# A change to a kernel

A Trainium2 kernel in raw Bass. Each change is traced through the code before it is run; then its result is given, and at the end why.

## The inputs

From the reference program:

~~~python
kernel_name = 'mk_flamingo_gated_d1_seqx_r8_87c24e'
~~~

The reference program's inputs, by name, type and shape:

~~~text
x: float32 [4, 512, 128]
ctx_2048: float32 [4, 77, 256]
mask_BxS2_if0: int32 [4, 77]
g_xattn: float32 [1]
g_ffn: float32 [1]
L0_xattn_W_in: float32 [128, 128]
L0_xattn_b_in: float32 [128]
L0_xattn_g_res: float32 [128]
L0_xattn_g_init: float32 [256]
L0_ffn_norm_gamma: float32 [128]
L0_ffn_slot_norm_gamma: float32 [128]
L0_ffn_slot_embeds: float32 [8, 64, 128]
L0_ffn_w1: float32 [8, 128, 512]
L0_ffn_b1: float32 [8, 512]
L0_ffn_w2: float32 [8, 512, 128]
L0_ffn_b2: float32 [8, 128]
~~~

## The kernel

This version passes the check below. Parts that the changes do not touch are left out, as marked.

~~~python
from contextlib import ExitStack
import numpy as np
import concourse.bass as bass
from concourse import mybir
F32 = mybir.dt.float32
BF16 = mybir.dt.bfloat16
F32R = mybir.dt.float32r
I32 = mybir.dt.int32
ALU = mybir.AluOpType
ACT = mybir.ActivationFunctionType
AX = mybir.AxisListType
P = 128
B, N, D = 4, 512, 128
NT = N // P
PL, DG = 77, 256
E, S = 8, 64
ES = E * S
ET = ES // P
HID = 4 * D
HT = HID // P
BS = B * S
LN_EPS = 1e-5
RMS_EPS = 1e-5
DEPOOL_EPS = 0.001
NORM_FLOOR = 1e-12
VROWS = E * HT + E + 3
V_B2, V_GRES, V_NG, V_SG = E * HT, E * HT + E, E * HT + E + 1, E * HT + E + 2
C_ID = 0
C_DEC = C_ID + P
C_TRI = C_DEC + PL + 1
C_Q = C_TRI + PL
C_BLK = C_Q + 1
C_SEL = C_BLK + B * B
C_ROWS = C_SEL + B
C_GINIT = C_ROWS + D
C_GATES = C_GINIT + D
C_ALL = C_GATES + 2
# ... lines 38 to 52 left out
def flamingo_kernel(nc, x, ctx_in, lens, W_in, b_in, slot_embeds, w1, w2, small, out):
    with ExitStack() as stack:
        def sb(name, shape, dt=F32):
            return stack.enter_context(nc.sbuf_tensor(name, shape, dt))
        def ps(name, shape=(P, 512)):
            return stack.enter_context(nc.psum_tensor(name, list(shape), F32))
        def sem(name):
            return stack.enter_context(nc.semaphore(name))
        cst = sb("cst", [P, C_ALL])
        ident = cst[:, C_ID:C_ID + P]
        x_sb = sb("x_sb", [P, B, N])
        x1 = sb("x1", [P, B, N])
        y_sb = x_sb
        cols = sb("cols", [P, VROWS])
        iota = sb("iota", [PL, N])
        tanh_g = sb("tanh_g", [P, 2])
        gn_gs = sb("gn_gs", [P, 1])
        W_sb = sb("W_sb", [P, D])
        WT = sb("WT", [P, D])
        slot_raw = sb("slot_raw", [P, ET, D])
        slot_sq = sb("slot_sq", [P, D])
        slot_ss = sb("slot_ss", [P, ET])
        slot_n = sb("slot_n", [P, ET, D])
        snT = sb("snT", [P, ES])
        snT_hi = sb("snT_hi", [P, ES], F32R)
        snT_lo = sb("snT_lo", [P, ES], F32R)
        ctx_sb = sb("ctx_sb", [PL, B, DG])
        ctx_sq = sb("ctx_sq", [PL, DG])
        ctx_ss = sb("ctx_ss", [PL, B])
        patch = sb("patch", [PL + 1, B, D])
        depool = sb("depool", [PL + 1, B, D])
        lens_i = sb("lens_i", [PL, B], I32)
        lens_f = sb("lens_f", [PL, B])
        bound_w = sb("bound_w", [PL, B])
        bound = sb("bound", [PL, B])
        hits = sb("hits", [PL, B, N], BF16)
        blk_bf = sb("blk_bf", [PL, B, B], BF16)
        ones_bf = sb("ones_bf", [B, PL + 1], BF16)
        bound_row = sb("bound_row", [B, N])
        cap = sb("cap", [B, N])
        count = sb("count", [B, N])
        plug_blk = sb("plug_blk", [B, B, N], BF16)
        onehot = sb("onehot", [PL + 1, N])
        half_neg = sb("half_neg", [P, NT * B])
        stats1 = sb("stats1", [P, B * NT, 6])
        mv1 = sb("mv1", [P, B * NT, 2])
        var1 = sb("var1", [P, B * NT])
        c1 = sb("c1", [P, B * NT])
        stats2 = sb("stats2", [P, NT, 6])
        mv2 = sb("mv2", [P, NT, 2])
        floor2 = sb("floor2", [P, NT])
# ... lines 104 to 110 left out
        zs = sb("zs", [P, B, NT, D + 1])
        zT_hi = sb("zT_hi", [P, NT, P], F32R)
        zT_lo = sb("zT_lo", [P, NT, P], F32R)
        logits0 = sb("logits0", [P, ES])
        cmax = sb("cmax", [P, ES])
        nmD = sb("nmD", [P, ET])
        nm_rows = sb("nm_rows", [P, ES])
        nmC = sb("nmC", [P, NT])
        sumC = sb("sumC", [P, NT])
        rD = sb("rD", [P, ET])
        rC = sb("rC", [P, B, NT])
        scC = sb("scC", [P, B, NT])
        Dn = sb("Dn", [P, NT, ES])
        C = sb("C", [P, NT, ES])
        CT = sb("CT", [P, B, ET, N])
        slots_sb = sb("slots_sb", [P, ET, D])
        slotsT = sb("slotsT", [P, E, B, S])
        w1_sb = sb("w1_sb", [P, E, HID])
        w2_sb = sb("w2_sb", [P, E, HT, D])
        h = sb("h", [P, 2, HT, BS])
        eoT = sb("eoT", [P, B, ES])
        eo = sb("eo", [P, ET, B, D])
        pL = [ps(f"pL{i}") for i in range(4)]
        pT = [ps(f"pT{i}") for i in range(2)]
        pM = ps("pM")
        pR = ps("pR")
        ld = {k: sem("ld_" + k) for k in ("small", "W", "slots", "ctx", "bin", "lens")}
        ld_x = [sem(f"ld_x{b}") for b in range(B)]
        ld_w = [sem(f"ld_w{e}") for e in range(E)]
        st_y = sem("st_y")
        s_half = sem("s_half")
        s_cap = sem("s_cap")
        s_bf = sem("s_bf")
        s_lensf = sem("s_lensf")
        s_cum = sem("s_cum")
        s_bound = sem("s_bound")
        s_hits = sem("s_hits")
        s_cnt = sem("s_cnt")
        s_plug = sem("s_plug")
        s_count = sem("s_count")
        s_colsp = sem("s_colsp")
        s_cols = sem("s_cols")
# ... lines 153 to 178 left out
        t_out = sem("t_out")
# ... lines 180 to 203 left out
        slotsT_ready = sem("slotsT_ready")
# ... lines 205 to 218 left out
        PER_TURN = NT + 2
        FIRST = 3 + NT
        HALF = NT // 2
        def t_hT(c):
            return FIRST + PER_TURN * (c - 2), 1
        def t_zT(c):
            return FIRST + PER_TURN * (c - 2) + 4, 1
        def t_C(b, i, ahead):
            if i == NT - 1:
                if ahead > 1:
                    return FIRST + PER_TURN * b + 1, 0
                u = FIRST + PER_TURN * (B - 2) + (0 if ahead else NT)
            else:
                if ahead:
                    return FIRST + PER_TURN * (b - 1) + (2, 3, 5)[i], (1, 0, 0)[i]
                u = FIRST + PER_TURN * (b - 1) + 1 + i
            return u, u % 2
        T2 = t_C(B - 1, NT - 1, 0)[0] + 1
        @block.sync
        def _(sp):
            sp.dma_start(x_sb[:, 0, :], x[0].rearrange("(p t) d -> p (t d)", t=NT)).then_inc(ld_x[0], 16)
            sp.dma_start(cst[:], small).then_inc(ld["small"], 16)
            sp.dma_start(W_sb[:], W_in).then_inc(ld["W"], 16)
            sp.dma_start(slot_raw[:], slot_embeds.rearrange("e s d -> (e s) d").rearrange("(j p) d -> p j d", p=P)).then_inc(ld["slots"], 16)
            for b in range(1, B):
                sp.dma_start(x_sb[:, b, :], x[b].rearrange("(p t) d -> p (t d)", t=NT)).then_inc(ld_x[b], 16)
            for e in range(E):
                sp.dma_start(w1_sb[:, e, :], w1[e]).then_inc(ld_w[e], 16)
                sp.dma_start(w2_sb[:, e, :, :], w2[e].rearrange("(j p) d -> p j d", p=P)).then_inc(ld_w[e], 16)
            for b in range(B):
                sp.wait_ge(y_ready, b + 1)
                sp.dma_start(out[b].rearrange("(p t) d -> p (t d)", t=NT), y_sb[:, b, :]).then_inc(st_y, 16)
            sp.wait_ge(st_y, 16 * B)
        @block.gpsimd
        def _(pool):
            nc.gpsimd.memset(half_neg[:], -0.5).then_inc(s_half, 1)
            nc.gpsimd.iota(iota[:], [[1, N]], base=0, channel_multiplier=0,
                           allow_small_or_imprecise_dtypes=True).then_inc(s_iota, 1)
            nc.gpsimd.memset(ms[:], 1.0).then_inc(s_ms, 1)
            nc.gpsimd.memset(ones_bf[:, 0:PL], 1.0).then_inc(s_bf, 1)
            nc.gpsimd.memset(ones_bf[:, PL:], 0.0).then_inc(s_bf, 1)
            pool.wait_ge(ld["lens"], 16)
            nc.gpsimd.tensor_copy(lens_f[:], lens_i[:]).then_inc(s_lensf, 1)
            pool.wait_ge(ld["small"], 16)
            nc.gpsimd.tensor_copy(blk_bf[:], cst[0:PL, C_BLK:C_BLK + B * B].rearrange("p (b c) -> p b c", b=B)).then_inc(s_bf, 1)
            nc.gpsimd.memset(zs[:, :, :, D:], 1.0).then_inc(s_ones, 1)
            def pow_half(dst, src, parts, n):
                return nc.gpsimd.tensor_tensor(dst, src, half_neg[0:parts, 0:n], ALU.pow)
            pool.wait_ge(s_half, 1)
            pool.wait_ge(s_var1, 1)
            pow_half(c1[:, 0:NT], var1[:, 0:NT], P, NT).then_inc(s_c1, 1)
            pool.wait_ge(s_ms0, 1)
            pow_half(rms[0:PL, 0:1], ms[0:PL, 0:1], PL, 1).then_inc(s_rms, 1)
            nc.gpsimd.memset(cap[:], float(PL - 1)).then_inc(s_cap, 1)
            pool.wait_ge(s_msr, 1)
            pow_half(rms[:, 1:], ms[:, 1:], P, B + ET - 1).then_inc(s_rms, 1)
            pool.wait_ge(s_var1, 2)
            pow_half(c1[:, NT:2 * NT], var1[:, NT:2 * NT], P, NT).then_inc(s_c1, 1)
            def second_scale(c):
                pool.wait_ge(var2_ready, c + 1)
                pow_half(c2[:], var2[:], P, NT).then_inc(c2_ready, 1)
            def norm1(c):
                tiles = bass.ds(c * NT, NT)
                mean = mv1[:, tiles, 0:1].broadcast_to([P, NT, D])
                nc.gpsimd.tensor_tensor(z1[:], x_sb[:, c, :].rearrange("p (t d) -> p t d", d=D), mean, ALU.subtract).then_inc(s_centred, 1)
                pool.wait_ge(s_centred, c)
                nc.gpsimd.tensor_tensor(z1[:], z1[:], c1[:, tiles].rearrange("p (t a) -> p t a", a=1).broadcast_to([P, NT, D]), ALU.mult).then_inc(z1_ready, 1)
            def keep_z(c):
                pool.wait_ge(z_ready, c + 1)
                if not isinstance(c, int) or c:
                    pool.wait_ge(zp_ready, c)
                nc.gpsimd.tensor_tensor(zs[:, c, :, 0:D], z[:], zs[:, 0, :, D:].broadcast_to([P, NT, D]), ALU.mult).then_inc(zs_ready, 1)
            def norm2(c):
                pool.wait_ge(zlo_ready, c)
                pool.wait_ge(zs_ready, c)
                pool.wait_ge(mv2_ready, c + 1)
                nc.gpsimd.tensor_tensor(z[:, HALF:, :], x1[:, c, HALF * D:].rearrange("p (t d) -> p t d", d=D),
                                        mv2[:, HALF:, 0:1].broadcast_to([P, NT - HALF, D]), ALU.subtract).then_inc(s_centred2, 1)
                second_scale(c)
                pool.wait_ge(c2_ready, c + 1)
                pool.wait_ge(s_centred2, c)
                nc.gpsimd.tensor_tensor(z[:, HALF:, :], z[:, HALF:, :], c2[:, HALF:].rearrange("p (t a) -> p t a", a=1).broadcast_to([P, NT - HALF, D]),
                                        ALU.mult).then_inc(zp_ready, 1)
            def shift0(b):
                pool.wait_ge(nm_rows_ready, b + 1)
                nc.gpsimd.tensor_tensor(Dn[:, 0, :], logits0[:], nm_rows[:], ALU.add).then_inc(shifted0, 1)
            pool.wait_ge(s_c1, 2)
            norm1(1)
            second_scale(0)
            keep_z(0)
            norm2(1)
            keep_z(1)
            pool.wait_ge(s_var1, 3)
            pow_half(c1[:, 2 * NT:], var1[:, 2 * NT:], P, NT * (B - 2)).then_inc(s_c1, 1)
            pool.wait_ge(s_c1, 3)
            norm1(2)
            def turn(b, more):
                shift0(b)
                norm2(b + 2)
                keep_z(b + 2)
                if more:
                    norm1(b + 3)
            with pool.Fori(0, B - 3) as b:
                turn(b, True)
            turn(B - 3, False)
            shift0(B - 2)
            shift0(B - 1)
        @block.scalar
        def _(act):
            act.dma_start(lens_i[:], lens).then_inc(ld["lens"], 16)
            act.dma_start(ctx_sb[:], ctx_in.rearrange("b p d -> p b d")).then_inc(ld["ctx"], 16)
            act.dma_start(patch[PL:PL + 1, :, :], b_in.rearrange("(a c d) -> a c d", a=1, c=1).broadcast_to([1, B, D])).then_inc(ld["bin"], 16)
            act.wait_ge(ld["ctx"], 16)
            for b in range(B):
                if b:
                    act.wait_ge(s_ctxss, b)
                nc.scalar.activation(ctx_sq[:], ctx_sb[:, b, :], ACT.Square, accum_out=ctx_ss[:, b:b + 1]).then_inc(s_ctxss, 1)
            act.wait_ge(ld["slots"], 16)
            for j in range(ET):
                if j:
                    act.wait_ge(s_slotss, j)
                nc.scalar.activation(slot_sq[:], slot_raw[:, j, :], ACT.Square, accum_out=slot_ss[:, j:j + 1]).then_inc(s_slotss, 1)
            act.wait_ge(ld["small"], 16)
            nc.scalar.activation(tanh_g[:], cst[:, C_GATES:C_GATES + 2], ACT.Tanh).then_inc(s_tanh, 1)
            def copy_out(u, dst, bank):
                act.wait_ge(t_done, u + 1)
                nc.scalar.activation(dst, pT[bank][:].rearrange("p (t q) -> p t q", q=P), ACT.Copy).then_inc(t_out, 1)
            def out_hT(c, use):
                act.wait_ge(a2_done, c)
                copy_out(use[0], hT[:], use[1])
            def out_zT(use):
                copy_out(use[0], zT_hi[:], use[1])
            def exp_C(b, i):
                act.wait_ge(max_done, 4 * b + i + 1)
                nc.scalar.activation(C[:, i, :], pL[i][:], ACT.Exp, bias=nmC[:, i:i + 1], accum_out=sumC[:, i:i + 1]).then_inc(expC_done, 1)
            def exp_D(b, i):
                if i == 0:
                    act.wait_ge(shifted0, b + 1)
                else:
                    act.wait_ge(shifted, (NT - 1) * b + i)
                nc.scalar.activation(Dn[:, i, :], Dn[:, i, :], ACT.Exp).then_inc(expD_done, 1)
            def out_C(b, i, after):
                u, bank = t_C(b, i, after)
                copy_out(u, CT[:, b, :, i * P:(i + 1) * P], bank)
            def keep_logits0(b):
                act.wait_ge(max_done, 4 * b + 1)
                nc.scalar.activation(logits0[:], pL[0][:], ACT.Copy).then_inc(cmax_begun, 1)
            def out_rows(b):
                act.wait_ge(nmT_done, b + 1)
                nc.scalar.activation(nm_rows[:], pR[:], ACT.Copy).then_inc(nm_rows_ready, 1)
            def out_slotsT(b):
                act.wait_ge(slotsT_done, b + 1)
                nc.scalar.activation(slotsT[:, :, b, :], pM[:].rearrange("p (e s) -> p e s", e=E), ACT.Copy,
                                     scale=cols[:, V_NG:V_NG + 1]).then_inc(slotsT_ready, 1)
            def tokens_softmax(c, after):
                exp_C(c, 2)
                out_C(c, 1, after)
                if after:
                    out_zT(t_zT(c + 1))
                exp_C(c, 3)
                out_C(c, 2, after)
            def turn(b, after):
                out_rows(b)
                if after > 1:
                    out_hT(b + 2, t_hT(b + 2))
                out_C(b, NT - 1, after)
                exp_D(b, 0)
                if after:
                    keep_logits0(b + 1)
                    exp_C(b + 1, 0)
                exp_D(b, 1)
                exp_D(b, 2)
                exp_D(b, 3)
                if after:
                    exp_C(b + 1, 1)
                    out_C(b + 1, 0, after - 1)
                    tokens_softmax(b + 1, after - 1)
                out_slotsT(b)
            copy_out(0, hT[:], 0)
            act.wait_ge(s_depp, 1)
            nc.scalar.activation(depool[:, 0, :], pL[3][0:PL + 1, 0:D], ACT.Copy).then_inc(s_dep0, 1)
            act.wait_ge(s_count, 1)
            for b in range(B):
                nc.scalar.activation(plug_blk[:, b, :], count[:], ACT.Relu, scale=cst[0:B, C_SEL + b:C_SEL + b + 1]).then_inc(s_plug, 1)
            out_hT(1, (1, 1))
            act.wait_ge(s_depp, 2)
            nc.scalar.activation(depool[:, 1:, :], pL[3][0:PL + 1, D:].rearrange("p (b d) -> p b d", d=D), ACT.Copy).then_inc(s_dep, 1)
            act.wait_ge(s_gg, 1)
            act.wait_ge(s_snTp, 1)
            nc.scalar.activation(snT[:], pL[2][:], ACT.Copy, scale=gn_gs[:, 0:1]).then_inc(s_snT, 1)
            act.wait_ge(s_snT, 1)
            nc.scalar.activation(snT_hi[:], snT[:], ACT.Copy).then_inc(s_snT, 1)
            out_zT((2, 0))
            keep_logits0(0)
            exp_C(0, 0)
            exp_C(0, 1)
            out_C(0, 0, 2)
            act.wait_ge(s_cols, 1)
            tokens_softmax(0, 2)
            with act.Fori(0, B - 2) as b:
# ... lines 419 to 421 left out
            for e in range(E):
                if e >= 2:
                    act.wait_ge(eoT_done, e - 1)
                for j in range(HT):
                    k = e * HT + j
                    act.wait_ge(h_done, k // 2 + 1)
                    nc.scalar.activation(h[:, e % 2, j, :], pL[(k // 2) % 4][:, (k % 2) * BS:(k % 2 + 1) * BS],
                                         ACT.Gelu, bias=cols[:, k:k + 1]).then_inc(gelu_done, 1)
        @block.vector
        def _(dve):
            steps = [0]
            def step(ins):
                steps[0] += 1
                ins.then_inc(s_dve, 1)
                dve.wait_ge(s_dve, steps[0])
            def mean_var1(b):
                dve.wait_ge(ld_x[b], 16)
                for t in range(NT):
                    last = nc.vector.bn_stats(stats1[:, b * NT + t, :], x_sb[:, b, t * D:(t + 1) * D])
                step(last)
                for t in range(NT):
                    last = nc.vector.bn_aggr(mv1[:, b * NT + t, :], stats1[:, b * NT + t, :])
                step(last)
            def shift_var1(b0, b1_):
                return nc.vector.tensor_scalar(var1[:, b0 * NT:b1_ * NT], mv1[:, b0 * NT:b1_ * NT, 1], 1e-10 / (1 + 1e-5), None, ALU.add)
            def make_onehot(c):
                dve.wait_ge(bc_done, c + 1)
                nc.vector.tensor_scalar(onehot[:], pR[0:PL + 1, :], cst[0:PL + 1, C_Q:C_Q + 1], None, ALU.is_equal).then_inc(onehot_ready, 1)
            def residual1(c):
                dve.wait_ge(a2_done, c + 1)
                nc.vector.scalar_tensor_tensor(x1[:, c, :], pM[:], tanh_g[:, 0:1], x_sb[:, c, :], ALU.mult, ALU.add).then_inc(x1_ready, 1)
            def stats_of_x1(c):
                for t in range(NT):
                    last = nc.vector.bn_stats(stats2[:, t, :], x1[:, c, t * D:(t + 1) * D])
                return last.then_inc(stats2_ready, 1)
            def aggregate():
                for t in range(NT):
                    last = nc.vector.bn_aggr(mv2[:, t, :], stats2[:, t, :])
                last.then_inc(mv2_ready, 1)
            def clamp_var2(c, link):
                dve.wait_ge(mv2_ready, c + 1)
                k = NORM_FLOOR ** 2 / D
                link(nc.vector.tensor_scalar(floor2[:], mv2[:, :, 1], LN_EPS, k, ALU.add, ALU.mult))
                nc.vector.tensor_tensor(var2[:], mv2[:, :, 1], floor2[:], ALU.max).then_inc(var2_ready, 1)
            def zT_rest(use):
                dve.wait_ge(t_out, use[0] + 1)
                nc.vector.tensor_tensor(zT_lo[:].rearrange("d t q -> d (t q)"), pT[use[1]][:],
                                        zT_hi[:].bitcast(F32).rearrange("d t q -> d (t q)"), ALU.subtract).then_inc(zlo_ready, 1)
            def norm2(c, tiles):
                dve.wait_ge(c2_ready, c + 1)
                if not isinstance(c, int) or c:
                    dve.wait_ge(zs_ready, c)
                for t in range(tiles):
                    last = nc.vector.tensor_scalar(z[:, t, :], x1[:, c, t * D:(t + 1) * D], mv2[:, t, 0:1], c2[:, t:t + 1],
                                                   ALU.subtract, ALU.mult)
                return last
            def norm1(c):
                for t in range(NT):
                    last = nc.vector.tensor_scalar(z1[:, t, :], x_sb[:, c, t * D:(t + 1) * D], mv1[:, c * NT + t, 0:1],
                                                   c1[:, bass.ds(c * NT + t, 1)], ALU.subtract, ALU.mult)
                last.then_inc(z1_ready, 1)
            def scale_patches(b0, b1_):
                for b in range(b0, b1_):
                    last = nc.vector.scalar_tensor_tensor(patch[0:PL, b, :], ctx_sb[:, b, 0:D], rms[0:PL, b:b + 1],
                                                          cst[0:PL, C_GINIT:C_GINIT + D], ALU.mult, ALU.mult)
                last.then_inc(s_patch, 1)
            mean_var1(0)
            shift_var1(0, 1).then_inc(s_var1, 1)
            dve.wait_ge(s_cum, 1)
            step(nc.vector.tensor_scalar(bound_w[:], pR[0:PL, 0:B], 1.0, float(N), ALU.is_lt, ALU.mult))
            step(nc.vector.scalar_tensor_tensor(bound[:], pR[0:PL, 0:B], -1.0, bound_w[:], ALU.add, ALU.add))
            dve.wait_ge(s_iota, 1)
            for b in range(B):
                nc.vector.tensor_scalar(hits[:, b, :], iota[:], bound[:, b:b + 1], None, ALU.is_equal).then_inc(s_hits, 1)
            dve.wait_ge(s_ms, 1)
            dve.wait_ge(s_ctxss, 1)
            nc.vector.tensor_scalar(ms[0:PL, 0:1], ctx_ss[:, 0:1], 1.0 / DG, RMS_EPS, ALU.mult, ALU.add).then_inc(s_ms0, 1)
            dve.wait_ge(s_c1, 1)
            norm1(0)
            dve.wait_ge(s_colsp, 1)
            nc.vector.tensor_copy(cols[:], pL[0][:, 0:VROWS]).then_inc(s_cols, 1)
            dve.wait_ge(s_rms, 1)
            scale_patches(0, 1)
            dve.wait_ge(s_cnt, 1)
            step(nc.vector.tensor_scalar(bound_row[:], pR[0:B, :], 1.0, None, ALU.min))
            dve.wait_ge(s_cap, 1)
            nc.vector.tensor_tensor_scan(count[:], bound_row[:], cap[:], -1.0, ALU.add, ALU.min).then_inc(s_count, 1)
            dve.wait_ge(s_cols, 1)
            dve.wait_ge(s_WTp, 1)
            nc.vector.tensor_scalar(WT[:], pL[1][:, 0:D], cols[:, V_GRES:V_GRES + 1], float((1 + 1e-5) ** -0.5), ALU.mult, ALU.mult).then_inc(s_WT, 1)
            dve.wait_ge(s_ctxss, B)
            dve.wait_ge(s_slotss, ET)
            nc.vector.tensor_scalar(ms[0:PL, 1:B], ctx_ss[:, 1:B], 1.0 / DG, RMS_EPS, ALU.mult, ALU.add)
            nc.vector.tensor_scalar(ms[:, B:], slot_ss[:], NORM_FLOOR ** 2, 1.0 / D, ALU.max, ALU.mult).then_inc(s_msr, 1)
            make_onehot(0)
            mean_var1(1)
# ... lines 518 to 520 left out
            for j in range(ET):
                last = nc.vector.tensor_scalar(slot_n[:, j, :], slot_raw[:, j, :], rms[:, B + j:B + j + 1], None, ALU.mult)
            last.then_inc(s_slotn, 1)
            nc.vector.tensor_tensor(gn_gs[:], cols[:, V_NG:V_NG + 1], cols[:, V_SG:V_SG + 1], ALU.mult).then_inc(s_gg, 1)
            dve.wait_ge(s_tanh, 1)
            residual1(0)
# ... lines 527 to 534 left out
            dve.wait_ge(s_snT, 2)
            nc.vector.tensor_tensor(snT_lo[:], snT[:], snT_hi[:].bitcast(F32), ALU.subtract).then_inc(snlo_ready, 1)
            zT_rest((2, 0))
            residual1(1)
# ... lines 539 to 543 left out
            def token_max(b, i):
                dve.wait_ge(logits_done, 4 * b + i + 1)
                return nc.vector.tensor_reduce(nmC[:, i:i + 1], pL[i][:], AX.X, ALU.max, negate=True)
            def slot_max(b, i):
                if i == 1:
                    dve.wait_ge(cmax_begun, b + 1)
                else:
                    dve.wait_ge(max_done, 4 * b + i)
                return nc.vector.tensor_tensor(cmax[:], logits0[:] if i == 1 else cmax[:], pL[i][:], ALU.max).then_inc(max_done, 1)
            def reduce_slot_max(b):
                dve.wait_ge(cmaxT_done, b + 1)
                nc.vector.tensor_reduce(nmD[:], pR[:].rearrange("p (j n) -> p j n", n=P), AX.X, ALU.max, negate=True).then_inc(nm_ready, 1)
            def shift(b, i):
                dve.wait_ge(nm_rows_ready, b + 1)
                nc.vector.tensor_tensor(Dn[:, i, :], pL[i][:], nm_rows[:], ALU.add).then_inc(shifted, 1)
            token_max(0, 0).then_inc(max_done, 1)
            token_max(0, 1)
# ... lines 561 to 571 left out
            LINKS = (1, 1, 2)
            def turn(b, before, after):
                links = [0]
                def link(ins):
                    links[0] += 1
                    ins.then_inc(s_dve, 1)
                    dve.wait_ge(s_dve, before + links[0])
                dve.wait_ge(expC_done, 4 * b + NT)
                nc.vector.reciprocal(rC[:, b, :], sumC[:]).then_inc(rC_ready, 1)
                shift(b, 1)
                if after > 1:
                    make_onehot(b + 2)
                shift(b, 2)
                shift(b, 3)
                if after:
                    token_max(b + 1, 0).then_inc(max_done, 1)
                if after > 1:
                    residual1(b + 2)
                    dve.wait_ge(x1_ready, b + 3)
                if after:
                    token_max(b + 1, 1)
                if after > 1:
                    stats_of_x1(b + 2)
                    dve.wait_ge(stats2_ready, b + 3)
                if after:
                    slot_max(b + 1, 1)
                if after > 1:
                    aggregate()
                    clamp_var2(b + 2, link)
                if after:
                    token_max(b + 1, 2)
                    slot_max(b + 1, 2)
                dve.wait_ge(slots_done, b + 1)
                nc.vector.reciprocal(rD[:, 0:ET - 1], pM[:, 0:(ET - 1) * (D + 1)].rearrange("p (j d) -> p j d", d=D + 1)[:, :, D])
                link(nc.vector.reciprocal(rD[:, ET - 1:], pR[:, D:D + 1]))
                nc.vector.tensor_tensor(slots_sb[:, 0:ET - 1, :], pM[:, 0:(ET - 1) * (D + 1)].rearrange("p (j d) -> p j d", d=D + 1)[:, :, 0:D],
                                        rD[:, 0:ET - 1].rearrange("p (j a) -> p j a", a=1).broadcast_to([P, ET - 1, D]), ALU.mult)
                nc.vector.tensor_scalar(slots_sb[:, ET - 1, :], pR[:, 0:D], rD[:, ET - 1:], None, ALU.mult).then_inc(slots_out, 1)
                if after > 1:
                    norm2(b + 2, HALF).then_inc(z_ready, 1)
                if after:
                    token_max(b + 1, 3)
                    slot_max(b + 1, 3)
                if after > 1:
                    zT_rest(t_zT(b + 2))
                if after:
                    reduce_slot_max(b + 1)
                assert links[0] == LINKS[after], links
            with dve.Fori(0, B - 2) as b:
                turn(b, base + LINKS[2] * b, 2)
            turn(B - 2, base + LINKS[2] * (B - 2), 1)
            turn(B - 1, base + LINKS[2] * (B - 2) + LINKS[1], 0)
            dve.wait_ge(rC_ready, B)
            nc.vector.tensor_scalar(scC[:], rC[:], tanh_g[:, 1:2], None, ALU.mult).then_inc(sc_ready, 1)
            dve.wait_ge(sc_ready, 1)
            def out_eo(i):
                dve.wait_ge(eo_done, i + 1)
                nc.vector.tensor_copy(eo[:, i, :, :], pT[i % 2][:].rearrange("p (b d) -> p b d", b=B)).then_inc(eo_ready, 1)
            for e in range(E):
                if e >= 3 and e % 2:
# ... lines 632 to 634 left out
                nc.vector.tensor_scalar(eoT[:, :, e * S:(e + 1) * S], bank[:, 0:BS].rearrange("p (b s) -> p b s", b=B),
                                        cols[:, V_B2 + e:V_B2 + e + 1], None, ALU.add).then_inc(eoT_ready, 1)
            out_eo(ET - 1)
            for b in range(B):
# ... lines 639 to 644 left out
        def _(pe):
            mm = nc.tensor.matmul
            pe.wait_ge(ld["small"], 16)
            pe.wait_ge(s_lensf, 1)
            mm(pR[0:PL, 0:B], cst[0:PL, C_TRI:C_TRI + PL], lens_f[:], start=True, stop=True).then_inc(s_cum, 1)
            nc.tensor.transpose(pL[0][:, 0:VROWS], cst[0:VROWS, C_ROWS:C_ROWS + D], cst[0:VROWS, C_ID:C_ID + VROWS]).then_inc(s_colsp, 1)
            pe.wait_ge(ld["W"], 16)
            nc.tensor.transpose(pL[1][:, 0:D], W_sb[:], ident).then_inc(s_WTp, 1)
            def transposes(u, bank, srcs, free):
                if free:
                    pe.wait_ge(t_out, u - 1)
                for k, src in enumerate(srcs):
                    last = nc.tensor.transpose(pT[bank][:, k * P:(k + 1) * P], src, ident)
                last.then_inc(t_done, 1)
            def tr_hT(c, use, free=True):
                pe.wait_ge(z1_ready, c + 1)
                transposes(*use, [z1[:, t, :] for t in range(NT)], free)
            def tr_zT(c, use, free=True):
                pe.wait_ge(z_ready, c + 1)
                if not isinstance(c, int) or c:
                    pe.wait_ge(zp_ready, c)
                transposes(*use, [z[:, t, :] for t in range(NT)], free)
            def spread_plug(c):
                mm(pR[0:PL + 1, :], ones_bf[:], plug_blk[:, c, :].rearrange("b (p t) -> b t p", t=NT), start=True, stop=True).then_inc(bc_done, 1)
            def residual_W(c):
                pe.wait_ge(t_out, (t_hT(c) if not isinstance(c, int) or c > 1 else (c, c))[0] + 1)
                for t in range(NT):
                    mm(pM[:, t * D:(t + 1) * D], hT[:, t, :], WT[:], start=(t == 0), stop=False)
            def residual_depool(c):
                pe.wait_ge(onehot_ready, c + 1)
                for t in range(NT):
                    last = mm(pM[:, t * D:(t + 1) * D], onehot[:, t * P:(t + 1) * P], depool[:, c, :], start=False, stop=(t == NT - 1))
                last.then_inc(a2_done, 1)
            def logits(b, i):
                if i and not (isinstance(b, int) and b == 0):
                    pe.wait_ge(shifted, (NT - 1) * (b - 1) + i)
                for n, (a, c) in enumerate(((zT_hi, snT_hi), (zT_lo, snT_hi), (zT_hi, snT_lo))):
                    last = mm(pL[i][:], a[:, i, :], c[:], start=(n == 0), stop=(n == 2))
                last.then_inc(logits_done, 1)
            pe.wait_ge(s_bf, 3)
            for b in range(B):
                pe.wait_ge(s_hits, b + 1)
                last = mm(pR[0:B, :], blk_bf[:, b, :], hits[:, b, :], start=(b == 0), stop=(b == B - 1))
            last.then_inc(s_cnt, 1)
            tr_hT(0, (0, 0), False)
            pe.wait_ge(ld["bin"], 16)
            pe.wait_ge(s_patch, 1)
            mm(pL[3][0:PL + 1, 0:D], cst[0:PL + 1, C_DEC:C_DEC + PL + 1], patch[:, 0, :], start=True, stop=True).then_inc(s_depp, 1)
            pe.wait_ge(s_plug, 1)
            spread_plug(0)
            pe.wait_ge(s_dep0, 1)
# ... lines 696 to 698 left out
            pe.wait_ge(s_patch, 2)
            mm(pL[3][0:PL + 1, D:], cst[0:PL + 1, C_DEC:C_DEC + PL + 1], patch[:, 1:, :].rearrange("p b d -> p (b d)"), start=True, stop=True).then_inc(s_depp, 1)
            pe.wait_ge(s_slotn, 1)
            for j in range(ET):
                last = nc.tensor.transpose(pL[2][:, j * P:(j + 1) * P], slot_n[:, j, :], ident)
            last.then_inc(s_snTp, 1)
            tr_hT(1, (1, 1), False)
            pe.wait_ge(s_plug, B)
            spread_plug(1)
            pe.wait_ge(s_dep, 1)
# ... lines 709 to 713 left out
            def tr_C(b, i, after):
                pe.wait_ge(expC_done, 4 * b + i + 1)
                transposes(*t_C(b, i, after), [C[:, i, j * P:(j + 1) * P] for j in range(ET)], True)
            def tr_cmax(b):
                pe.wait_ge(max_done, 4 * b + NT)
                for j in range(ET):
                    last = nc.tensor.transpose(pR[:, j * P:(j + 1) * P], cmax[:, j * P:(j + 1) * P], ident)
                last.then_inc(cmaxT_done, 1)
            def tr_nm(b):
                pe.wait_ge(nm_ready, b + 1)
                for j in range(ET):
                    last = nc.tensor.transpose(pR[:, j * P:(j + 1) * P], nmD[:, j:j + 1].broadcast_to([P, P]), ident)
                last.then_inc(nmT_done, 1)
            def maxima_and_C(c, after, between):
                tr_C(c, 1, after)
                if after:
                    tr_zT(c + 1, t_zT(c + 1))
                between()
                tr_cmax(c)
                tr_C(c, 2, after)
                if after:
                    pe.wait_ge(zlo_ready, c + 2)
                    logits(c + 1, 0)
                tr_nm(c)
# ... lines 738 to 743 left out
            def turn(b, after):
                def slots(t):
                    pe.wait_ge(expD_done, 4 * b + t + 1)
                    for j in range(ET):
                        dst = pM[:, j * (D + 1):(j + 1) * (D + 1)] if j < ET - 1 else pR[:, 0:D + 1]
                        last = mm(dst, Dn[:, t, j * P:(j + 1) * P], zs[:, b, t, :],
                                  start=(t == 0 and j in (0, ET - 1)), stop=(t == NT - 1 and j >= ET - 2))
                    return last
                def tr_slots():
                    pe.wait_ge(slots_out, b + 1)
                    for j in range(ET):
                        last = nc.tensor.transpose(pM[:, j * P:(j + 1) * P], slots_sb[:, j, :], ident)
                    last.then_inc(slotsT_done, 1)
                if after > 1:
                    tr_hT(b + 2, t_hT(b + 2))
                tr_C(b, NT - 1, after)
                if after > 1:
                    pe.wait_ge(nm_rows_ready, b + 1)
                    spread_plug(b + 2)
                    residual_W(b + 2)
                if after:
                    logits(b + 1, 1)
                if after > 1:
                    residual_depool(b + 2)
                if after:
                    logits(b + 1, 2)
                    logits(b + 1, 3)
                pe.wait_ge(zs_ready, b + 1)
                if after > 1:
                    pe.wait_ge(x1_ready, b + 3)
                else:
                    pe.wait_ge(slotsT_ready, b)
                slots(0)
                slots(1)
                slots(2)
                slots(3).then_inc(slots_done, 1)
                if after:
                    tr_C(b + 1, 0, after - 1)
                    maxima_and_C(b + 1, after - 1, tr_slots)
                else:
                    tr_slots()
            with pe.Fori(0, B - 2) as b:
                turn(b, 2)
            turn(B - 2, 1)
            turn(B - 1, 0)
            def hidden(e):
                pe.wait_ge(ld_w[e], 32)
                for j in range(HT):
                    k = e * HT + j
                    if k % 2 == 0 and k >= 8:
                        pe.wait_ge(gelu_done, k - 6)
                    last = mm(pL[(k // 2) % 4][:, (k % 2) * BS:(k % 2 + 1) * BS], w1_sb[:, e, j * P:(j + 1) * P],
                              slotsT[:, e, :, :].rearrange("d b s -> d (b s)"), start=True, stop=True)
                    if k % 2:
                        last.then_inc(h_done, 1)
            def down(e):
                pe.wait_ge(gelu_done, HT * (e + 1))
                bank = pM if e % 2 == 0 else pR
                if e >= 2:
                    pe.wait_ge(eoT_ready, e - 1)
                for j in range(HT):
                    last = mm(bank[:, 0:BS], w2_sb[:, e, j, :], h[:, e % 2, j, :], start=(j == 0), stop=(j == HT - 1))
                last.then_inc(eoT_done, 1)
            def tr_eo(i):
                pe.wait_ge(eoT_ready, 2 * i + 2)
                if i >= 2:
                    pe.wait_ge(eo_ready, i - 1)
                for b in range(B):
                    last = nc.tensor.transpose(pT[i % 2][:, b * P:(b + 1) * P], eoT[:, b, i * P:(i + 1) * P], ident)
                last.then_inc(eo_done, 1)
            pe.wait_ge(slotsT_ready, B)
            hidden(0)
            pe.wait_ge(t_out, T2)
            for e in range(E):
                if e + 1 < E:
                    hidden(e + 1)
                if e >= 2 and e % 2 == 0:
                    tr_eo(e // 2 - 1)
                down(e)
            tr_eo(ET - 1)
            pe.wait_ge(eo_ready, ET)
            pe.wait_ge(gelu_done, E * HT)
            for b in range(B):
                for t in range(NT):
# ... lines 828 to 830 left out
_INS = ['x', 'ctx_2048', 'mask_BxS2_if0', 'L0_xattn_W_in', 'L0_xattn_b_in', 'L0_ffn_slot_embeds', 'L0_ffn_w1',
        'L0_ffn_w2', 'small']
def kernel(**inputs):
# ... lines 834 to 849 left out
    for name in _INS:
        a = _np.ascontiguousarray(given[name])
        arrays[f"in_{name}"] = a
        args.append(nc.dram_tensor(f"in_{name}", a.shape, _mybir.dt.from_np(a.dtype), kind="ExternalInput").ap())
    y = nc.dram_tensor("out_y", (B, N, D), F32, kind="ExternalOutput").ap()
# ... lines 855 to 858 left out
~~~

## The check

Each version is built for the chip and then run in the instruction-level simulator with its race detector on. The run must end, and the outputs must be finite and agree with the reference within bounds. A version can fail by a data race, a semaphore race, a deadlock, NaN or inf, wrong values, a read of memory that it has not written, or a refusal by the build. The simulator fills memory that was never written with NaN and refuses most reads of bytes that still belong to an earlier tile.

## Change 1, to the kernel above

~~~diff
--- before.py
+++ after.py
@@ -64,19 +64,15 @@
         x1 = sb("x1", [P, B, N])
         y_sb = x_sb
         cols = sb("cols", [P, VROWS])
-        iota = sb("iota", [PL, N])
         tanh_g = sb("tanh_g", [P, 2])
         gn_gs = sb("gn_gs", [P, 1])
         W_sb = sb("W_sb", [P, D])
         WT = sb("WT", [P, D])
-        slot_raw = sb("slot_raw", [P, ET, D])
         slot_sq = sb("slot_sq", [P, D])
         slot_ss = sb("slot_ss", [P, ET])
-        slot_n = sb("slot_n", [P, ET, D])
         snT = sb("snT", [P, ES])
         snT_hi = sb("snT_hi", [P, ES], F32R)
         snT_lo = sb("snT_lo", [P, ES], F32R)
-        ctx_sb = sb("ctx_sb", [PL, B, DG])
         ctx_sq = sb("ctx_sq", [PL, DG])
         ctx_ss = sb("ctx_ss", [PL, B])
         patch = sb("patch", [PL + 1, B, D])
@@ -85,13 +81,8 @@
         lens_f = sb("lens_f", [PL, B])
         bound_w = sb("bound_w", [PL, B])
         bound = sb("bound", [PL, B])
-        hits = sb("hits", [PL, B, N], BF16)
         blk_bf = sb("blk_bf", [PL, B, B], BF16)
         ones_bf = sb("ones_bf", [B, PL + 1], BF16)
-        bound_row = sb("bound_row", [B, N])
-        cap = sb("cap", [B, N])
-        count = sb("count", [B, N])
-        plug_blk = sb("plug_blk", [B, B, N], BF16)
         onehot = sb("onehot", [PL + 1, N])
         half_neg = sb("half_neg", [P, NT * B])
         stats1 = sb("stats1", [P, B * NT, 6])
@@ -123,20 +114,37 @@
         Dn = sb("Dn", [P, NT, ES])
         C = sb("C", [P, NT, ES])
         CT = sb("CT", [P, B, ET, N])
+        iota = CT[0:PL, B - 1, 0, :]
+        bound_row = CT[0:B, B - 1, 1, :]
+        cap = CT[0:B, B - 1, 2, :]
+        count = CT[0:B, B - 1, 3, :]
         slots_sb = sb("slots_sb", [P, ET, D])
-        slotsT = sb("slotsT", [P, E, B, S])
+        slotsT_hi = sb("slotsT_hi", [P, E, B, S], F32R)
+        slotsT_lo = sb("slotsT_lo", [P, E, B, S], F32R)
         w1_sb = sb("w1_sb", [P, E, HID])
+        w1_hi = sb("w1_hi", [P, E, HID], F32R)
+        w1_lo = sb("w1_lo", [P, E, HID], F32R)
         w2_sb = sb("w2_sb", [P, E, HT, D])
-        h = sb("h", [P, 2, HT, BS])
-        eoT = sb("eoT", [P, B, ES])
+        h = C[:].rearrange("p t q -> p (t q)").rearrange("p (u j q) -> p u j q", u=2, j=HT)
+        Dn_flat = Dn[:].rearrange("p t q -> p (t q)")
+        slot_raw = Dn_flat[:, 0:ET * D].rearrange("p (j d) -> p j d", d=D)
+        slot_n = Dn_flat[:, ET * D:2 * ET * D].rearrange("p (j d) -> p j d", d=D)
+        hits = Dn_flat[0:PL, 2 * ET * D:2 * ET * D + B * N // 2].bitcast(BF16).rearrange("p (b n) -> p b n", b=B)
+        eoT = zs[:].rearrange("p b t d -> p (b t d)")[:, 0:B * ES].rearrange("p (b q) -> p b q", b=B)
         eo = sb("eo", [P, ET, B, D])
+        eo_flat = eo[:].rearrange("p j b d -> p (j b d)")
+        ctx_sb = eo_flat[0:PL, 0:B * DG].rearrange("p (b d) -> p b d", b=B)
+        plug_blk = eo_flat[0:B, B * DG:B * DG + B * N // 2].bitcast(BF16).rearrange("p (b n) -> p b n", b=B)
         pL = [ps(f"pL{i}") for i in range(4)]
         pT = [ps(f"pT{i}") for i in range(2)]
         pM = ps("pM")
         pR = ps("pR")
         ld = {k: sem("ld_" + k) for k in ("small", "W", "slots", "ctx", "bin", "lens")}
         ld_x = [sem(f"ld_x{b}") for b in range(B)]
-        ld_w = [sem(f"ld_w{e}") for e in range(E)]
+        ld_w = sem("ld_w")
+        w_hi_ready = sem("w_hi_ready")
+        w_lo_ready = sem("w_lo_ready")
+        slotsT_split = sem("slotsT_split")
         st_y = sem("st_y")
         s_half = sem("s_half")
         s_cap = sem("s_cap")
@@ -239,12 +247,12 @@
             sp.dma_start(x_sb[:, 0, :], x[0].rearrange("(p t) d -> p (t d)", t=NT)).then_inc(ld_x[0], 16)
             sp.dma_start(cst[:], small).then_inc(ld["small"], 16)
             sp.dma_start(W_sb[:], W_in).then_inc(ld["W"], 16)
-            sp.dma_start(slot_raw[:], slot_embeds.rearrange("e s d -> (e s) d").rearrange("(j p) d -> p j d", p=P)).then_inc(ld["slots"], 16)
+            sp.dma_start(slot_raw, slot_embeds.rearrange("e s d -> (e s) d").rearrange("(j p) d -> p j d", p=P)).then_inc(ld["slots"], 16)
             for b in range(1, B):
                 sp.dma_start(x_sb[:, b, :], x[b].rearrange("(p t) d -> p (t d)", t=NT)).then_inc(ld_x[b], 16)
             for e in range(E):
-                sp.dma_start(w1_sb[:, e, :], w1[e]).then_inc(ld_w[e], 16)
-                sp.dma_start(w2_sb[:, e, :, :], w2[e].rearrange("(j p) d -> p j d", p=P)).then_inc(ld_w[e], 16)
+                sp.dma_start(w1_sb[:, e, :], w1[e]).then_inc(ld_w, 16)
+                sp.dma_start(w2_sb[:, e, :, :], w2[e].rearrange("(j p) d -> p j d", p=P)).then_inc(ld_w, 16)
             for b in range(B):
                 sp.wait_ge(y_ready, b + 1)
                 sp.dma_start(out[b].rearrange("(p t) d -> p (t d)", t=NT), y_sb[:, b, :]).then_inc(st_y, 16)
@@ -252,7 +260,7 @@
         @block.gpsimd
         def _(pool):
             nc.gpsimd.memset(half_neg[:], -0.5).then_inc(s_half, 1)
-            nc.gpsimd.iota(iota[:], [[1, N]], base=0, channel_multiplier=0,
+            nc.gpsimd.iota(iota, [[1, N]], base=0, channel_multiplier=0,
                            allow_small_or_imprecise_dtypes=True).then_inc(s_iota, 1)
             nc.gpsimd.memset(ms[:], 1.0).then_inc(s_ms, 1)
             nc.gpsimd.memset(ones_bf[:, 0:PL], 1.0).then_inc(s_bf, 1)
@@ -269,7 +277,7 @@
             pow_half(c1[:, 0:NT], var1[:, 0:NT], P, NT).then_inc(s_c1, 1)
             pool.wait_ge(s_ms0, 1)
             pow_half(rms[0:PL, 0:1], ms[0:PL, 0:1], PL, 1).then_inc(s_rms, 1)
-            nc.gpsimd.memset(cap[:], float(PL - 1)).then_inc(s_cap, 1)
+            nc.gpsimd.memset(cap, float(PL - 1)).then_inc(s_cap, 1)
             pool.wait_ge(s_msr, 1)
             pow_half(rms[:, 1:], ms[:, 1:], P, B + ET - 1).then_inc(s_rms, 1)
             pool.wait_ge(s_var1, 2)
@@ -312,21 +320,29 @@
             pow_half(c1[:, 2 * NT:], var1[:, 2 * NT:], P, NT * (B - 2)).then_inc(s_c1, 1)
             pool.wait_ge(s_c1, 3)
             norm1(2)
+            def split_w1(b):
+                for k in range(2):
+                    pool.wait_ge(w_hi_ready, 2 * b + k + 1)
+                    nc.gpsimd.tensor_tensor(w1_lo[:, 2 * b + k, :], w1_sb[:, 2 * b + k, :], w1_hi[:, 2 * b + k, :].bitcast(F32),
+                                            ALU.subtract).then_inc(w_lo_ready, 1)
             def turn(b, more):
                 shift0(b)
                 norm2(b + 2)
                 keep_z(b + 2)
                 if more:
                     norm1(b + 3)
+                split_w1(b)
             with pool.Fori(0, B - 3) as b:
                 turn(b, True)
             turn(B - 3, False)
             shift0(B - 2)
+            split_w1(B - 2)
             shift0(B - 1)
+            split_w1(B - 1)
         @block.scalar
         def _(act):
             act.dma_start(lens_i[:], lens).then_inc(ld["lens"], 16)
-            act.dma_start(ctx_sb[:], ctx_in.rearrange("b p d -> p b d")).then_inc(ld["ctx"], 16)
+            act.dma_start(ctx_sb, ctx_in.rearrange("b p d -> p b d")).then_inc(ld["ctx"], 16)
             act.dma_start(patch[PL:PL + 1, :, :], b_in.rearrange("(a c d) -> a c d", a=1, c=1).broadcast_to([1, B, D])).then_inc(ld["bin"], 16)
             act.wait_ge(ld["ctx"], 16)
             for b in range(B):
@@ -368,7 +384,7 @@
                 nc.scalar.activation(nm_rows[:], pR[:], ACT.Copy).then_inc(nm_rows_ready, 1)
             def out_slotsT(b):
                 act.wait_ge(slotsT_done, b + 1)
-                nc.scalar.activation(slotsT[:, :, b, :], pM[:].rearrange("p (e s) -> p e s", e=E), ACT.Copy,
+                nc.scalar.activation(slotsT_hi[:, :, b, :], pM[:].rearrange("p (e s) -> p e s", e=E), ACT.Copy,
                                      scale=cols[:, V_NG:V_NG + 1]).then_inc(slotsT_ready, 1)
             def tokens_softmax(c, after):
                 exp_C(c, 2)
@@ -377,10 +393,14 @@
                     out_zT(t_zT(c + 1))
                 exp_C(c, 3)
                 out_C(c, 2, after)
+            def split_w1(b, k):
+                act.wait_ge(ld_w, 16 * 2 * E)
+                nc.scalar.activation(w1_hi[:, 2 * b + k, :], w1_sb[:, 2 * b + k, :], ACT.Copy).then_inc(w_hi_ready, 1)
             def turn(b, after):
                 out_rows(b)
                 if after > 1:
                     out_hT(b + 2, t_hT(b + 2))
+                split_w1(b, 0)
                 out_C(b, NT - 1, after)
                 exp_D(b, 0)
                 if after:
@@ -389,6 +409,7 @@
                 exp_D(b, 1)
                 exp_D(b, 2)
                 exp_D(b, 3)
+                split_w1(b, 1)
                 if after:
                     exp_C(b + 1, 1)
                     out_C(b + 1, 0, after - 1)
@@ -399,7 +420,7 @@
             nc.scalar.activation(depool[:, 0, :], pL[3][0:PL + 1, 0:D], ACT.Copy).then_inc(s_dep0, 1)
             act.wait_ge(s_count, 1)
             for b in range(B):
-                nc.scalar.activation(plug_blk[:, b, :], count[:], ACT.Relu, scale=cst[0:B, C_SEL + b:C_SEL + b + 1]).then_inc(s_plug, 1)
+                nc.scalar.activation(plug_blk[:, b, :], count, ACT.Relu, scale=cst[0:B, C_SEL + b:C_SEL + b + 1]).then_inc(s_plug, 1)
             out_hT(1, (1, 1))
             act.wait_ge(s_depp, 2)
             nc.scalar.activation(depool[:, 1:, :], pL[3][0:PL + 1, D:].rearrange("p (b d) -> p b d", d=D), ACT.Copy).then_inc(s_dep, 1)
@@ -492,7 +513,7 @@
             step(nc.vector.scalar_tensor_tensor(bound[:], pR[0:PL, 0:B], -1.0, bound_w[:], ALU.add, ALU.add))
             dve.wait_ge(s_iota, 1)
             for b in range(B):
-                nc.vector.tensor_scalar(hits[:, b, :], iota[:], bound[:, b:b + 1], None, ALU.is_equal).then_inc(s_hits, 1)
+                nc.vector.tensor_scalar(hits[:, b, :], iota, bound[:, b:b + 1], None, ALU.is_equal).then_inc(s_hits, 1)
             dve.wait_ge(s_ms, 1)
             dve.wait_ge(s_ctxss, 1)
             nc.vector.tensor_scalar(ms[0:PL, 0:1], ctx_ss[:, 0:1], 1.0 / DG, RMS_EPS, ALU.mult, ALU.add).then_inc(s_ms0, 1)
@@ -503,9 +524,9 @@
             dve.wait_ge(s_rms, 1)
             scale_patches(0, 1)
             dve.wait_ge(s_cnt, 1)
-            step(nc.vector.tensor_scalar(bound_row[:], pR[0:B, :], 1.0, None, ALU.min))
+            step(nc.vector.tensor_scalar(bound_row, pR[0:B, :], 1.0, None, ALU.min))
             dve.wait_ge(s_cap, 1)
-            nc.vector.tensor_tensor_scan(count[:], bound_row[:], cap[:], -1.0, ALU.add, ALU.min).then_inc(s_count, 1)
+            nc.vector.tensor_tensor_scan(count, bound_row, cap, -1.0, ALU.add, ALU.min).then_inc(s_count, 1)
             dve.wait_ge(s_cols, 1)
             dve.wait_ge(s_WTp, 1)
             nc.vector.tensor_scalar(WT[:], pL[1][:, 0:D], cols[:, V_GRES:V_GRES + 1], float((1 + 1e-5) ** -0.5), ALU.mult, ALU.mult).then_inc(s_WT, 1)
@@ -616,6 +637,9 @@
                     zT_rest(t_zT(b + 2))
                 if after:
                     reduce_slot_max(b + 1)
+                dve.wait_ge(slotsT_ready, b + 1)
+                nc.vector.scalar_tensor_tensor(slotsT_lo[:, :, b, :], pM[:].rearrange("p (e s) -> p e s", e=E), cols[:, V_NG:V_NG + 1],
+                                               slotsT_hi[:, :, b, :].bitcast(F32), ALU.mult, ALU.subtract).then_inc(slotsT_split, 1)
                 assert links[0] == LINKS[after], links
             with dve.Fori(0, B - 2) as b:
                 turn(b, base + LINKS[2] * b, 2)
@@ -772,7 +796,7 @@
                 if after > 1:
                     pe.wait_ge(x1_ready, b + 3)
                 else:
-                    pe.wait_ge(slotsT_ready, b)
+                    pe.wait_ge(slotsT_split, b)
                 slots(0)
                 slots(1)
                 slots(2)
@@ -787,13 +811,14 @@
             turn(B - 2, 1)
             turn(B - 1, 0)
             def hidden(e):
-                pe.wait_ge(ld_w[e], 32)
+                pe.wait_ge(w_lo_ready, e + 1)
                 for j in range(HT):
                     k = e * HT + j
                     if k % 2 == 0 and k >= 8:
                         pe.wait_ge(gelu_done, k - 6)
-                    last = mm(pL[(k // 2) % 4][:, (k % 2) * BS:(k % 2 + 1) * BS], w1_sb[:, e, j * P:(j + 1) * P],
-                              slotsT[:, e, :, :].rearrange("d b s -> d (b s)"), start=True, stop=True)
+                    for n, (a, c) in enumerate(((w1_hi, slotsT_hi), (w1_hi, slotsT_lo), (w1_lo, slotsT_hi))):
+                        last = mm(pL[(k // 2) % 4][:, (k % 2) * BS:(k % 2 + 1) * BS], a[:, e, j * P:(j + 1) * P],
+                                  c[:, e, :, :].rearrange("d b s -> d (b s)"), start=(n == 0), stop=(n == 2))
                     if k % 2:
                         last.then_inc(h_done, 1)
             def down(e):
@@ -811,7 +836,7 @@
                 for b in range(B):
                     last = nc.tensor.transpose(pT[i % 2][:, b * P:(b + 1) * P], eoT[:, b, i * P:(i + 1) * P], ident)
                 last.then_inc(eo_done, 1)
-            pe.wait_ge(slotsT_ready, B)
+            pe.wait_ge(slotsT_split, B)
             hidden(0)
             pe.wait_ge(t_out, T2)
             for e in range(E):
~~~

### Trace

1. The diff, hunk by hunk.
- Allocations: `iota`, `slot_raw`, `slot_n`, `ctx_sb`, `hits`, `bound_row`, `cap`, `count` and `plug_blk` lose their own memory. They become views of `CT[.., B-1, ..]`, `Dn` and `eo`. `h` becomes a view of `C`, and `eoT` a view of `zs`. `slotsT` becomes `slotsT_hi` and `slotsT_lo`; `w1_hi` and `w1_lo` are new.
- Semaphores: one `ld_w`; new `w_hi_ready`, `w_lo_ready`, `slotsT_split`.
- SP: slot and weight DMAs use the new names.
- Pool: `split_w1(b)` subtracts for `w1_lo`, two experts a turn.
- Act: `out_slotsT` writes `slotsT_hi`; `split_w1(b, k)` writes `w1_hi`.
- DVE: a `scalar_tensor_tensor` at the end of each turn reads `pM` and `slotsT_hi` and writes `slotsT_lo`.
- PE: `slotsT_split` replaces `slotsT_ready` in two waits; `hidden` runs three matmuls per slice and waits `w_lo_ready`.

2. Does it fit? The large terms in bytes per partition are: `w1_sb/hi/lo` 49152, `CT` 32768, `w2_sb` 16384, `x_sb` and `x1` 16384, `slotsT_hi/lo` 16384, `Dn` and `C` 16384, `zs` 8256, `eo` 8192. With the rest, and about 6 KB guessed for the unprinted `z`, `z1` and `hT`, the total is near 201 KB against about 212,800. More than 5 KiB is spare.

3. Do the views fit and stay disjoint? `Dn` has 2048 elements: `slot_raw` 0:512, `slot_n` 512:1024, `hits` 1024:2048 (2048 bf16). `eo` has 2048: `ctx_sb` 0:1024, `plug_blk` 1024:2048. `zs` has 2064 and `eoT` takes 2048. `h` is 2*4*256 = 2048, exactly `C`. The four `CT` views differ in the third index. All fit.

4. Can a new owner overwrite a view too early? `Dn[:, 0, :]` is first written by `shift0(0)` after `nm_rows_ready` 1. That follows `nm_ready`, the maxima and the logits, which need `snT`, made from the transposes of `slot_n`; DVE's read of `slot_raw` is behind `s_slotn`. The `hits` matmuls precede those transposes on PE. `CT[:, 3]` is written only in the last turns, long after `s_plug` and `s_count`. `eo` is written after `eo_done`, when `patch` and every `spread_plug` are finished. Closed.

5. Does `h` overwrite `C` while PE reads it? The first Gelu waits `h_done` 1, raised by a matmul behind every `tr_C` on PE, and the Trainium skill's TensorE page says matmuls complete in program order. `eoT` writes wait `eoT_done`, behind all `slots` matmuls that read `zs`; the last `keep_z` is covered by `zs_ready`. Closed.

6. Weight counts. `ld_w` gets 16 DMAs of 16, 256 in all, and the only wait is `16 * 2 * E` = 256, the complete total, so no partial mixture can satisfy it. Pool calls `split_w1` for b = 0, 1, 2, 3, waiting `w_hi_ready` 1..8. The Act loop's calls are partly left out; the intended turns 0..3 give 8 increments. Expert e waits `w_lo_ready` e+1, which also implies `w1_hi[e]` and, through Act's wait, `w2_sb`. No cycle appears: Act does not wait on `w_lo_ready`.

7. Are the three-term matmuls legal in a shared bank? Each k opens its half with `start=(n == 0)` and closes it before the next k starts. Clearing the bank's bits at odd k leaves the finished even half's data intact. All operands are F32R. Operands of the Pool subtraction are in SBUF; the DVE op has one PSUM tensor, `pM`. Fine.

8. Who protects `pM` for the new DVE reader? Before, `pM` with transposed slots was read only by Act's `out_slotsT(b)`. Now DVE also reads it after `dve.wait_ge(slotsT_ready, b + 1)`, at the very end of DVE turn b. The question is what makes PE's next write to `pM` wait for that.

9. Turn 2 and turn 3 on PE: the first write to `pM` is `slots(0)`, behind `pe.wait_ge(slotsT_split, b)`, with b = 2 or 3. That covers the DVE reads of turns 1 and 2. The final `slotsT_split` wait for B covers turn 3. These close.

10. Turn 0: no split has happened yet. Turn 1 (`after` = 2) is different: the first `pM` write is `residual_W(3)`, `mm(pM[:, t * D:(t + 1) * D], hT[:, t, :], WT[:], start=(t == 0), ...)`. `slotsT_split` is waited on only in the `else` branch, which this turn does not take. The waits ahead of it in PE turn 1:
- `z1_ready` 4: Pool `norm1(3)` in Pool turn 0, behind `keep_z(2)` and `z_ready` 3, which DVE raises in turn 0 before `token_max(1, 3)`. Earlier than the split.
- `tr_C(1, 3)`: `expC_done` 8, needing `max_done` 8 from `slot_max(1, 3)` in DVE turn 0. Earlier than the split.
- `nm_rows_ready` 2: Act `out_rows(1)`, needing `nmT_done` 2, needing `nm_ready` 2 from `reduce_slot_max(1)`. That is the DVE instruction directly before the split, still not behind it.
- `t_out` 14 for `t_hT(3)` = (13, 1): Act `out_hT(3)`, with `a2_done` 3 and `t_done` 14, both from PE.

11. Act's order covers only its own read: `out_slotsT(0)` precedes `out_rows(1)`. It raises `slotsT_ready` 1, and from that moment DVE's split(0) and the chain `out_rows(1)`, `out_hT(3)`, `residual_W(3)` proceed independently. The first PE wait satisfied by DVE turn 1 is `onehot_ready` 4 (or `shifted` 4 for `logits(2, 1)`), and both stand after `residual_W`. Pool has no wait on the split either.

12. Could the left-out PE lines 738 to 743 hide an order? They sit ahead of `turn` and are unchanged, so they cannot name `slotsT_split`. Even a wait there within `maxima_and_C(1)` would precede turn 1's work; DVE turn 1 increments come too late for it to be likely. Each engine runs its own `Fori`, with no barrier printed.

13. So DVE's read of all 512 columns of `pM` for b = 0 and PE's write of `pM` for c = 3 have no order. They share one bank and all quadrants. The Trainium skill's PSUM page says a TensorE write with a VectorE read of one bank and quadrant at once is a collision. On values, `slotsT_lo` could be garbage, but the missing order is met first and does not depend on timing.

14. Forecast: counts, space and aliases hold. The one fault is the unordered `pM` pair in turn 1, which a race detector should report; wrong values rank behind it.

Verdict before the run: it fails with a data race (chance of passing: 5 in 100).

### Result

The version failed with a data race.

~~~text
PsumBankConflict: PSUM bank conflict (core 0): PE WRITE(pM) and the earlier DVE READ(pM) both use PSUM bank 6, partitions 0-31, and nothing orders them: the earlier instruction is DVE instruction #134 and engine PE is only synchronized with DVE instructions through #133.
Prior Instruction I-795 : DVE TensorScalarPtr out=[dt.float32r@slotsT_lo_set:R[DVE_tmp_793][[2048, 128], [256, 8], [1, 64]]] in=[dt.float32@pM_set:[[512, 128], [1, 512]], dt.float32@cols_set+41:[[43, 128], [1, 1]], dt.float32@slotsT_hi_set:R[DVE_tmp_796][[2048, 128], [256, 8], [1, 64]]] op0=AluOpType.mult reverse0=False op1=AluOpType.subtract reverse1=False apply_transpose=False is_tensor_scalar_addr=False is_scalar_tensor_tensor=True is_tensor_tensor_scan=False negate_second_output=False  update:S[slotsT_split]++1
Current Instruction I-1066 :  PE Matmult wait:S[t_out]>=R[PE_tmp_1063] out=[dt.float32@pM_set:[[512, 128], [1, 128]]] in=[dt.float32@WT_set:[[128, 128], [1, 128]], dt.float32@hT_set:[[512, 128], [1, 128]]] start_tensor_calc=True stop_tensor_calc=False tile_size=(128, 128) tile_position=(0, 0) 
~~~

## Trying a fix

Step 10 found this fault. DVE instruction #134, I-795, is the `slotsT_lo` split reading `pM`, bank 6. The PE write I-1066 is the first `residual_W` matmul in loop turn 1. PE's knowledge through #133 ends just before the split. That branch needs `slotsT_split` at least `b`.

~~~diff
--- before.py
+++ after.py
@@ -785,4 +785,5 @@
                     pe.wait_ge(nm_rows_ready, b + 1)
                     spread_plug(b + 2)
+                    pe.wait_ge(slotsT_split, b)
                     residual_W(b + 2)
                 if after:
~~~

At b = 0 the wait asks for zero and passes. At b = 1 it follows the split of DVE turn 0, which needs only Act and PE work of turn 0, so no cycle is expected. Turns 2 and 3 already wait. No memory is added. The remaining risk is a second fault behind this one, in the aliased views, the left-out Act loop or the numbers; the walk through the printed lines shows none. Chance of passing: 88 in 100.

The patched version passed the check.

The run confirms that no order was missing on `pM` beyond the one added, as far as the check sees; the patched version was not run on a chip. The patch cures the fault, giving up only the overlap of the split with `residual_W`; the wait could also stand before `spread_plug(b + 2)`. The forecast's "needs only Act and PE work of turn 0" is false: DVE's `norm2(2, HALF)` precedes the split and waits for Pool's `c2_ready` 3.

## Why change 1 failed

The deciding rule comes from the message and the Trainium skill's PSUM page: a TensorE write and a VectorE read of one bank and quadrant must be kept apart.

In the kernel before change 1 the only reader of the transposed slots in `pM` was Act's `out_slotsT(0)`. It precedes `out_rows(1)` on Act, and PE waits `nm_rows_ready` 2 before the write. A chip can meet `PSUM_COLLISION` and wrong data in `slotsT_lo` whenever the two overlap.

The trace in hindsight. The forecast was right. Step 10 decided it by tracing the main waits ahead of `residual_W(3)` and ending at `reduce_slot_max(1)`, "the DVE instruction directly before the split", which the message bears out. It does not list the `t_out` waits of earlier transposes, which are for earlier Act copies and do not reach the split, nor PE's own earlier wait for `nm_ready` 2 in `tr_nm(1)`.

Step 11 is loose in "The first PE wait satisfied by DVE turn 1 is `onehot_ready` 4": in the failing order `logits(2, 1)` waits `shifted` 4 first, and `onehot_ready` 4 comes after it in `residual_depool(3)`. The alternative in its brackets is the true one.

Step 12 rested on left-out lines with "too late for it to be likely"; the message settles that doubt. Step 6 assumed the unseen Act loop calls, and step 2 guessed three buffers; the patched version leaves no failure there.

To carry over. When a change adds a second engine's read of a PSUM bank that a loop reuses, follow the waits before the next write in each branch and trip, and check that one reaches past the new read itself, not only up to its predecessor on that engine.
